# A change to a kernel

A Trainium2 kernel in Tile for eight cores. Each change is traced through the code before it is run; then its result is given, and at the end why.

## The inputs

From the reference program:

~~~python
kernel_name = 'mk_sandwich_d1_jaxref_r4_0ccf14'
_drawn_inputs = setup_float32
def setup_float32(seed: int=0):
    np.random.seed(seed)
    _w = jnp.asarray
    def _L0_attn_setup():
        import jax, jax.numpy as jnp
        import numpy as np
        HIDDEN = 256
        NUM_HEAD = 16
        HEAD_DIM = HIDDEN // NUM_HEAD
        B, S = (2, 512)
        key = jax.random.key(0)
        ks = jax.random.split(key, 9)
        std = 1.0 / np.sqrt(HIDDEN)
        x = jax.random.normal(ks[0], (B, S, HIDDEN), dtype=jnp.float32)
        Wq = jax.random.normal(ks[1], (HIDDEN, HIDDEN), dtype=jnp.float32) * std
        Wk = jax.random.normal(ks[2], (HIDDEN, HIDDEN), dtype=jnp.float32) * std
        Wv = jax.random.normal(ks[3], (HIDDEN, HIDDEN), dtype=jnp.float32) * std
        Wo = jax.random.normal(ks[4], (HIDDEN, HIDDEN), dtype=jnp.float32) * std
        bq = jax.random.normal(ks[5], (HIDDEN,), dtype=jnp.float32) * std
        bk = jax.random.normal(ks[6], (HIDDEN,), dtype=jnp.float32) * std
        bv = jax.random.normal(ks[7], (HIDDEN,), dtype=jnp.float32) * std
        bo = jax.random.normal(ks[8], (HIDDEN,), dtype=jnp.float32) * std
        return {'x': x, 'Wq': Wq, 'bq': bq, 'Wk': Wk, 'bk': bk, 'Wv': Wv, 'bv': bv, 'Wo': Wo, 'bo': bo}
    _L0_attn_in = _L0_attn_setup()
    def _L0_ffn_setup():
        import jax, jax.numpy as jnp
        import numpy as np
        HIDDEN = 256
        INTER = 1024
        key = jax.random.key(0)
        k1, k2, k3, k4, k5 = jax.random.split(key, 5)
        hidden_states = jax.random.normal(k1, (4, 512, HIDDEN), dtype=jnp.float32)
        W1 = jax.random.normal(k2, (HIDDEN, INTER), dtype=jnp.float32) * (1.0 / np.sqrt(HIDDEN))
        b1 = jax.random.normal(k3, (INTER,), dtype=jnp.float32) * 0.02
        W2 = jax.random.normal(k4, (INTER, HIDDEN), dtype=jnp.float32) * (1.0 / np.sqrt(INTER))
        b2 = jax.random.normal(k5, (HIDDEN,), dtype=jnp.float32) * 0.02
        return {'hidden_states': hidden_states, 'W1': W1, 'b1': b1, 'W2': W2, 'b2': b2}
    _L0_ffn_in = _L0_ffn_setup()
    _d = {'L0_attn_x': _L0_attn_in['x'], 'L0_attn_Wq': _L0_attn_in['Wq'], 'L0_attn_bq': _L0_attn_in['bq'], 'L0_attn_Wk': _L0_attn_in['Wk'], 'L0_attn_bk': _L0_attn_in['bk'], 'L0_attn_Wv': _L0_attn_in['Wv'], 'L0_attn_bv': _L0_attn_in['bv'], 'L0_attn_Wo': _L0_attn_in['Wo'], 'L0_attn_bo': _L0_attn_in['bo'], 'L0_ffn_W1': _L0_ffn_in['W1'], 'L0_ffn_b1': _L0_ffn_in['b1'], 'L0_ffn_W2': _L0_ffn_in['W2'], 'L0_ffn_b2': _L0_ffn_in['b2']}
    _x0 = _d['L0_attn_x']
    _d['L0_attn_x'] = jax.random.normal(jax.random.fold_in(jax.random.key(0), 1), (1, 4096, 256), dtype=_x0.dtype)
    del _x0
    return _d
def setup_float32(seed=0):
    import zlib
    import numpy as np
    out = dict(_drawn_inputs(seed))
    spreads = {}
    factors = {'L0_attn_bk': 8.0, 'L0_ffn_b1': 4.787, 'L0_ffn_b2': 3.454}
    for name, (base, spread) in spreads.items():
        noise = np.random.default_rng([zlib.crc32(name.encode()), seed]).standard_normal(out[name].shape)
        drawn = base * np.exp(spread * noise) if base else spread * noise
        out[name] = jnp.asarray(drawn.astype(out[name].dtype))
    for name, factor in factors.items():
        out[name] = (out[name] * factor).astype(out[name].dtype)
    return out
def setup_inputs():
    return {k: jnp.asarray(v).astype(jnp.bfloat16) for k, v in setup_float32(0).items()}
~~~

## The kernel

This version passes the check below.

~~~python
import numpy as np
import concourse.bass as bass
import concourse.tile as tile
from concourse import mybir
BF = mybir.dt.bfloat16
F32 = mybir.dt.float32
ALU = mybir.AluOpType
ACTF = mybir.ActivationFunctionType
NCH = 4
ORDER = [3, 0, 1, 2]
EPS = 1e-5
GROUPS = [list(range(8))]
def input_shard_spec():
    return {}
def _consts():
    import ml_dtypes
    ident = np.eye(128, dtype=np.float32).astype(ml_dtypes.bfloat16)
    p = np.arange(128)
    par = np.stack([(p // 16) % 2 == 0, (p // 16) % 2 == 1], 1).astype(np.float32).astype(ml_dtypes.bfloat16)
    di = np.arange(16)
    mask = np.stack([(8 * di[None, :] + r >= p[:, None]) for r in range(8)], 0)
    mask = mask.transpose(1, 0, 2).astype(np.float32).astype(ml_dtypes.bfloat16)
    return ident, par, mask
DIAG = [
    [(0, 0), (1, 0)],
    [(0, 1), (1, 1), (0, 6)],
    [(0, 2), (1, 2), (0, 4)],
    [(0, 3), (1, 3), (0, 5), (1, 5)],
]
DIAG_HALF = [(1, 4), (1, 6), (0, 7), (1, 7)]
def make_sets(c):
    banks = []
    full = [[(0, t, 0, 128), (1, t, 0, 128)] for t in range(8 * c)]
    diag = [[(b, 8 * c + e, 16 * e, 128 - 16 * e) for b, e in row] for row in [DIAG_HALF] + DIAG]
    for us in (full + diag[1:] + diag[:1] if c == ORDER[0] else diag + full):
        for j in range(4):
            banks.append((j, us, sum(2 * u[3] for u in us)))
    sets, cur = [], []
    for bk_ in banks:
        if len(cur) == 3 or (cur and cur[0][2] != bk_[2]):
            sets.append(cur)
            cur = []
        cur.append(bk_)
    sets.append(cur)
    return sets
def kernel(tc, ins, outs):
    nc = tc.nc
    x = ins["L0_attn_x"]
    out = outs[0]
    ident_np, par_np, mask_np = _consts()
    ident_d = nc.inline_tensor(ident_np, name="c_ident")
    par_d = nc.inline_tensor(par_np, name="c_par")
    mask_d = nc.inline_tensor(mask_np, name="c_mask")
    from contextlib import ExitStack
    with ExitStack() as st:
        cp = st.enter_context(tc.sbuf_pool(name="cp", bufs=1))
        wp = st.enter_context(tc.sbuf_pool(name="wp", bufs=2))
        pp = st.enter_context(tc.sbuf_pool(name="pp", bufs=10))
        ps = st.enter_context(tc.psum_pool(name="ps", bufs=1))
        st.enter_context(tc.manual_schedule())
        xf = x[0]
        xk_v = xf.rearrange("(g i p) d -> g p i d", i=4, p=128)
        xo_v = xf.rearrange("(g r p) d -> g p r d", r=8, p=128)
        xq_v = xf.rearrange("(c p r) d -> c p r d", p=128, r=8)
        xk = [cp.tile([128, 4, 256], BF, name=f"xk{g}") for g in range(2)]
        xo = cp.tile([128, 3, 256], BF, name="xo")
        xq = cp.tile([128, NCH, 256], BF, name="xq")
        ident = cp.tile([128, 128], BF, name="ident")
        wk = cp.tile([128, 2, 256], BF, name="wk")
        wq = cp.tile([128, 2, 256], BF, name="wq")
        wv = cp.tile([128, 2, 256], BF, name="wv")
        bk = cp.tile([128, 2], BF, name="bk")
        par = cp.tile([128, 2], BF, name="par")
        brow = cp.tile([128, 512], BF, name="brow")
        ones0 = cp.tile([128, 512], BF, name="ones0")
        bvB = cp.tile([128, 256], BF, name="bvB")
        mask = cp.tile([128, 16], BF, name="mask")
        epsT = cp.tile([128, 1], F32, name="epsT")
        neghalf = cp.tile([128, 8], F32, name="neghalf")
        scr = cp.tile([128, 2], F32, name="scr")
        c0 = ORDER[0]
        pidA = nc.scalar.partition_id()
        nc.sync.dma_start(out=xk[0][:, 0:1, :], in_=xk_v[0, :, 0:1, :])
        nc.sync.dma_start(out=xk[0][:, 1:4, :], in_=xk_v[0, :, 1:4, :])
        nc.scalar.dma_start(out=xq[:, c0, :].unsqueeze(1), in_=xq_v[c0, :, bass.ds(pidA, 1), :])
        nc.sync.dma_start(out=ident[:], in_=ident_d[:])
        nc.scalar.dma_start(out=xo[:, 0, :].unsqueeze(1), in_=xo_v[1, :, bass.ds(pidA, 1), :])
        nc.sync.dma_start(out=wk[:], in_=ins["L0_attn_Wk"].rearrange("(k p) n -> p k n", p=128))
        nc.sync.dma_start(out=wq[:], in_=ins["L0_attn_Wq"].rearrange("(k p) n -> p k n", p=128))
        nc.vector.memset(epsT[:], EPS)
        nc.vector.memset(brow[:], 0.0)
        nc.vector.memset(ones0[:], 0.0)
        nc.vector.memset(ones0[0:1, :], 1.0)
        nc.sync.dma_start(out=brow[0:1, 0:256], in_=ins["L0_attn_bk"][:].unsqueeze(0))
        nc.sync.dma_start(out=brow[0:1, 256:512], in_=ins["L0_attn_bq"][:].unsqueeze(0))
        nc.sync.dma_start(out=par[:], in_=par_d[:])
        nc.sync.dma_start(out=bk[:], in_=ins["L0_attn_bk"].rearrange("(b p) -> p b", p=128))
        nc.sync.dma_start(out=wv[:], in_=ins["L0_attn_Wv"].rearrange("(k p) n -> p k n", p=128))
        nc.sync.dma_start(out=bvB[:], in_=ins["L0_attn_bv"][:].partition_broadcast(128))
        nc.sync.dma_start(out=xk[1][:], in_=xk_v[1])
        pid = nc.sync.partition_id()
        for G in (1, 2):
            nc.sync.dma_start(out=xo[:, G, :].unsqueeze(1), in_=xo_v[G + 1, :, bass.ds(pid, 1), :])
        for c in ORDER[1:]:
            nc.sync.dma_start(out=xq[:, c, :].unsqueeze(1), in_=xq_v[c, :, bass.ds(pid, 1), :])
        nc.sync.dma_start(out=mask[:].unsqueeze(1), in_=mask_d[:, bass.ds(pid, 1), :])
        V = [cp.tile([128, 4, 16, 32], BF, name=f"V{g}") for g in range(2)]
        KT = [cp.tile([128, 2, 512], BF, name=f"KT{g}") for g in range(2)]
        KVo = [cp.tile([128, 768], BF, name=f"KVo{G}") for G in range(3)]
        KVg = [cp.tile([128, 8, 768], BF, name=f"KVg{G}") for G in range(3)]
        Y = [cp.tile([128, 256], BF, name=f"Y{c}") for c in range(NCH)]
        every = [cp.tile([128, 8, 256], BF, name=f"E{c}") for c in range(NCH)]
        OnT = [cp.tile([128, 16, 32], BF, name=f"OnT{i}") for i in range(2)]
        Qz = {c: cp.tile([128, 2, 2, 128], BF, name=f"Qz{c}") for c in range(NCH)}
        parf = cp.tile([128, 2], F32, name="parf")
        wo = cp.tile([128, 4, 256], BF, name="wo")
        w1 = cp.tile([128, 2, 1024], BF, name="w1")
        w2 = cp.tile([128, 8, 256], BF, name="w2")
        b1p = cp.tile([128, 1024], BF, name="b1p")
        b2p = cp.tile([128, 256], BF, name="b2p")
        def ktile(t, r, b):
            if t < 8:
                return KT[t // 4][r, b, (t % 4) * 128:(t % 4 + 1) * 128]
            return KVg[t // 8 - 1][r, t % 8, b * 128:(b + 1) * 128]
        def vtile(t, head):
            if t < 8:
                return V[t // 4][:, t % 4, head, :]
            return KVg[t // 8 - 1][:, t % 8, 256 + 32 * head:288 + 32 * head]
        def vo(G):
            return KVo[G][:, 256:768].rearrange("p (h d) -> p h d", d=32)
        cc = st.enter_context(tc.collective(
            replica_groups=GROUPS, shared_outs=[k[:] for k in KVg] + [e[:] for e in every], sems=3 + NCH))
        nc.gpsimd.memset(neghalf[:], -0.5)
        nc.gpsimd.memset(vo(0)[:, :, 16:32], 1.0)
        nc.gpsimd.memset(V[0][:, :, :, 16:32], 1.0)
        def rstd(mv, i0, n, tag):
            rs = wp.tile([128, n], F32, tag="rs" + tag, name="rs")
            nc.gpsimd.tensor_scalar(out=rs[:], in0=mv[:, i0:i0 + n, 1], scalar1=EPS, scalar2=None, op0=ALU.add)
            nc.gpsimd.tensor_tensor(out=rs[:], in0=rs[:], in1=neghalf[:, 0:n], op=ALU.pow)
            return rs
        def rstd_sqrt(mv, i0, n, tag):
            rs = wp.tile([128, n], F32, tag="rs" + tag, name="rs")
            nc.scalar.activation(rs[:], mv[:, i0:i0 + n, 1], ACTF.Sqrt, bias=epsT[:])
            return rs
        def bnst(stt, srcs, i0=0):
            for i, src in enumerate(srcs):
                nc.vector.bn_stats(stt[:, i0 + i, :], src)
        def bnag(mv, stt, n, i0=0):
            for i in range(n):
                nc.vector.bn_aggr(mv[:, i0 + i, :], stt[:, i0 + i, :])
        def stats(srcs, mv):
            stt = wp.tile([128, 4, 6], F32, tag="stt", bufs=4, name="stt")
            bnst(stt, srcs)
            bnag(mv, stt, len(srcs))
        def norm(out_, src, mv, rs, i):
            nc.vector.tensor_scalar(out=out_, in0=src, scalar1=mv[:, i, 0:1], scalar2=rs[:, i:i + 1],
                                    op0=ALU.subtract, op1=ALU.mult)
        def mbank():
            return ps.tile([128, 512], F32, tag="m", bufs=1, name="mbank")
        def transposes(dst, xn, n):
            for i in range(n):
                for k in range(2):
                    nc.tensor.transpose(dst[:, k, i * 128:(i + 1) * 128],
                                        xn[:, i, k * 128:(k + 1) * 128], ident[:])
        def vproj(pv, xT, i):
            for k in range(2):
                nc.tensor.matmul(pv, lhsT=xT[:, k, i * 128:(i + 1) * 128], rhs=wv[:, k, :],
                                 start=(k == 0), stop=(k == 1))
        def vevac(dst, pv):
            n = dst.shape[1] if len(dst.shape) == 4 else None
            bv = bvB[:].rearrange("p (h d) -> p h d", d=16)
            if n is None:
                nc.vector.tensor_tensor(out=dst, in0=pv.rearrange("p (h d) -> p h d", d=16), in1=bv, op=ALU.add)
            else:
                nc.vector.tensor_tensor(out=dst, in0=pv.rearrange("p i (h d) -> p i h d", d=16),
                                        in1=bv.unsqueeze(1).to_broadcast([128, n, 16, 16]), op=ALU.add)
        def kproj(pk, xT, b, n0, n):
            for k in range(2):
                nc.tensor.matmul(pk, lhsT=wk[:, k, b * 128:(b + 1) * 128], rhs=xT[:, k, n0:n0 + n],
                                 start=(k == 0), stop=(k == 1))
        def kprojb(pk, xT, n0, n):
            for b in range(2):
                for k in range(2):
                    nc.tensor.matmul(pk[:, b, :], lhsT=wk[:, k, b * 128:(b + 1) * 128], rhs=xT[:, k, n0:n0 + n],
                                     start=(k == 0), stop=False)
                nc.tensor.matmul(pk[:, b, :], lhsT=brow[:, b * 128:(b + 1) * 128], rhs=ones0[:, 0:n],
                                 start=False, stop=True)
        readyK, readyV, readyQ = set(), set(), set()
        def send(G):
            inc = cc.remote_dma_broadcast_einops(KVg[G][:], KVo[G][:], remote_sem=cc.sems[G], repeat="R p f -> S p R f")
            cc.wait_inc(cc.sems[G], inc, acquire=[KVg[G][:]])
            readyK.update(range(8 * G + 8, 8 * G + 16))
            readyV.update(range(8 * G + 8, 8 * G + 16))
        nc.scalar.activation(scr[:, 0:1], epsT[:], ACTF.Sqrt)
        warm = ps.tile([128, 512], F32, tag="o", bufs=1, name="warm")
        def warmup(n):
            for _ in range(n):
                nc.tensor.matmul(warm[:], lhsT=ones0[:, 0:128], rhs=ones0[:], start=True, stop=True)
        warmup(10)
        stA = wp.tile([128, 5, 6], F32, tag="stA", bufs=1, name="stA")
        mvA = wp.tile([128, 4, 2], F32, tag="mvA", bufs=1, name="mvA")
        mvQ = wp.tile([128, 1, 2], F32, tag="mvQ", bufs=1, name="mvQ")
        xnA = wp.tile([128, 2, 256], BF, tag="xnA", bufs=1, name="xnA")
        xnB = wp.tile([128, 3, 256], BF, tag="xnB", bufs=1, name="xnB")
        bnst(stA, [xk[0][:, i, :] for i in range(4)])
        bnag(mvA, stA, 4)
        rsA = rstd_sqrt(mvA, 0, 4, "A")
        nc.vector.bn_stats(stA[:, 4, :], xq[:, c0, :])
        nc.vector.bn_aggr(mvQ[:, 0, :], stA[:, 4, :])
        rsQ = rstd_sqrt(mvQ, 0, 1, "Q")
        nc.scalar.activation(scr[:, 1:2], rsQ[:], ACTF.Exp)
        nc.vector.reciprocal(rsA[:], rsA[:])
        norm(xnA[:, 0, :], xk[0][:, 0, :], mvA, rsA, 0)
        nc.vector.reciprocal(rsQ[:], rsQ[:])
        norm(xnA[:, 1, :], xq[:, c0, :], mvQ, rsQ, 0)
        norm(xnB[:, 0, :], xk[0][:, 1, :], mvA, rsA, 1)
        SA = ps.tile([128, 3, 512], F32, tag="s", bufs=2, name="SA")
        SB = ps.tile([128, 3, 512], F32, tag="s", bufs=2, name="SB")
        ptA = SA[:, 0, :].bitcast(BF)[:, 0:512].rearrange("p (k f) -> p k f", k=2)
        transposes(ptA, xnA, 2)
        xTA = wp.tile([128, 2, 256], BF, tag="xTA", bufs=1, name="xTA")
        nc.vector.tensor_copy(xTA[:], ptA)
        pkA = SA[:, 1, 0:256].rearrange("p (b f) -> p b f", b=2)
        pqA = SA[:, 2, 0:256].rearrange("p (b f) -> p b f", b=2)
        for b in range(2):
            for k in range(2):
                nc.tensor.matmul(pqA[:, b, :], lhsT=wq[:, k, b * 128:(b + 1) * 128], rhs=xTA[:, k, 128:256],
                                 start=(k == 0), stop=False)
            nc.tensor.matmul(pqA[:, b, :], lhsT=brow[:, 256 + b * 128:384 + b * 128], rhs=ones0[:, 0:128],
                             start=False, stop=True)
        kprojb(pkA, xTA, 0, 128)
        for i in (1, 2):
            norm(xnB[:, i, :], xk[0][:, 1 + i, :], mvA, rsA, 1 + i)
        nc.gpsimd.tensor_copy(parf[:], par[:])
        nc.scalar.activation(Qz[c0][:, 0, :, :], pqA, ACTF.Copy, scale=parf[:, 0:1])
        nc.vector.tensor_scalar(out=Qz[c0][:, 1, :, :], in0=pqA, scalar1=parf[:, 1:2], scalar2=None, op0=ALU.mult)
        nc.scalar.copy(KT[0][:, :, 0:128], pkA)
        readyK.add(0)
        readyQ.add(c0)
        def prologue_B():
            ptB = SB[:, 0, :].bitcast(BF)[:, 0:768].rearrange("p (k f) -> p k f", k=2)
            transposes(ptB, xnB, 3)
            xTB = wp.tile([128, 2, 384], BF, tag="xTB", bufs=1, name="xTB")
            nc.vector.tensor_copy(xTB[:], ptB)
            for b in range(2):
                kproj(SB[:, 1 + b, 0:384], xTB, b, 0, 384)
                nc.vector.tensor_scalar(out=KT[0][:, b, 128:512], in0=SB[:, 1 + b, 0:384], scalar1=bk[:, b:b + 1],
                                        scalar2=None, op0=ALU.add)
            readyK.update((1, 2, 3))
            return xTB
        def background(xTB):
            mvC = wp.tile([128, 5, 2], F32, tag="mvC", bufs=1, name="mvC")
            stC = wp.tile([128, 5, 6], F32, tag="stC", bufs=1, name="stC")
            xnC1 = wp.tile([128, 2, 256], BF, tag="xnC1", bufs=1, name="xnC1")
            xnC2 = wp.tile([128, 3, 256], BF, tag="xnC2", bufs=1, name="xnC2")
            src = [xo[:, 0, :]] + [xk[1][:, i, :] for i in range(4)]
            bnst(stC, src[0:2])
            bnag(mvC, stC, 2)
            rsC1 = rstd(mvC, 0, 2, "C1")
            bnst(stC, src[2:5], 2)
            bnag(mvC, stC, 3, 2)
            rsC2 = rstd(mvC, 2, 3, "C2")
            for i in range(2):
                norm(xnC1[:, i, :], src[i], mvC, rsC1, i)
            mbV = ps.tile([128, 512], F32, tag="o", bufs=1, name="mbV")
            pv = mbV[:].rearrange("p (i n) -> p i n", i=2)
            vproj(pv[:, 0, :], xTA, 0)
            vproj(pv[:, 1, :], xTB, 0)
            vevac(V[0][:, 0:2, :, 0:16], pv)
            readyV.update((0, 1))
            yield
            pt = mbank()[:].bitcast(BF)[:, 0:512].rearrange("p (k f) -> p k f", k=2)
            transposes(pt, xnC1, 2)
            xTC1 = wp.tile([128, 2, 256], BF, tag="xTC1", bufs=1, name="xTC1")
            nc.vector.tensor_copy(xTC1[:], pt)
            for i in range(3):
                nc.vector.tensor_scalar(out=xnC2[:, i, :], in0=src[2 + i], scalar1=mvC[:, 2 + i, 0:1],
                                        scalar2=rsC2[:, i:i + 1], op0=ALU.subtract, op1=ALU.mult)
            yield
            pkt = mbank()
            pk = pkt[:].rearrange("p (b f) -> p b f", b=2)
            kprojb(pk, xTC1, 0, 256)
            pvt = ps.tile([128, 512], F32, tag="o", bufs=1, name="pvt")
            pv = pvt[:].rearrange("p (i n) -> p i n", i=2)
            for i in range(2):
                vproj(pv[:, i, :], xTC1, i)
            nc.vector.tensor_copy(KVo[0][:, 0:256].rearrange("p (b f) -> p b f", b=2), pk[:, :, 0:128])
            vevac(vo(0)[:, :, 0:16], pv[:, 0, :])
            send(0)
            nc.vector.tensor_copy(KT[1][:, :, 0:128], pk[:, :, 128:256])
            readyK.add(4)
            nc.gpsimd.memset(V[1][:, :, :, 16:32], 1.0)
            pt = mbank()[:].bitcast(BF)[:, 0:768].rearrange("p (k f) -> p k f", k=2)
            transposes(pt, xnC2, 3)
            xTC2 = wp.tile([128, 2, 384], BF, tag="xTC2", bufs=1, name="xTC2")
            nc.vector.tensor_copy(xTC2[:], pt)
            yield
            pk = mbank()
            kproj(pk[:, 0:384], xTC2, 0, 0, 384)
            nc.vector.tensor_scalar(out=KT[1][:, 0, 128:512], in0=pk[:, 0:384], scalar1=bk[:, 0:1],
                                    scalar2=None, op0=ALU.add)
            pk = ps.tile([128, 512], F32, tag="o", bufs=1, name="pk2")
            kproj(pk[:, 0:384], xTC2, 1, 0, 384)
            vevac(V[1][:, 0, :, 0:16], pv[:, 1, :])
            readyV.add(4)
            nc.vector.tensor_scalar(out=KT[1][:, 1, 128:512], in0=pk[:, 0:384], scalar1=bk[:, 1:2],
                                    scalar2=None, op0=ALU.add)
            readyK.update((5, 6, 7))
            yield
            pv = mbank()[:].rearrange("p (i n) -> p i n", i=2)
            for i in range(2):
                vproj(pv[:, i, :], xTB, 1 + i)
            vevac(V[0][:, 2:4, :, 0:16], pv)
            readyV.update((2, 3))
            yield
            mvD = wp.tile([128, 2, 2], F32, tag="mvD", bufs=1, name="mvD")
            xnD = wp.tile([128, 2, 256], BF, tag="xnD", bufs=1, name="xnD")
            stats([xo[:, 1 + i, :] for i in range(2)], mvD)
            rsD = rstd(mvD, 0, 2, "D")
            yield
            pv = mbank()[:].rearrange("p (i n) -> p i n", i=2)
            for i in range(2):
                vproj(pv[:, i, :], xTC2, i)
            vevac(V[1][:, 1:3, :, 0:16], pv)
            readyV.update((5, 6))
            for G in (1, 2):
                nc.gpsimd.memset(vo(G)[:, :, 16:32], 1.0)
            for i in range(2):
                norm(xnD[:, i, :], xo[:, 1 + i, :], mvD, rsD, i)
            yield
            mb = mbank()
            pt = mb[:].bitcast(BF)[:, 0:512].rearrange("p (k f) -> p k f", k=2)
            transposes(pt, xnD, 2)
            xTD = wp.tile([128, 2, 256], BF, tag="xTD", bufs=1, name="xTD")
            vproj(mb[:, 256:512], xTC2, 2)
            nc.vector.tensor_copy(xTD[:], pt)
            vevac(V[1][:, 3, :, 0:16], mb[:, 256:512])
            readyV.add(7)
            yield
            pk = mbank()[:].rearrange("p (b f) -> p b f", b=2)
            for b in range(2):
                kproj(pk[:, b, :], xTD, b, 0, 256)
            for b in range(2):
                for G in (1, 2):
                    nc.vector.tensor_scalar(out=KVo[G][:, b * 128:(b + 1) * 128],
                                            in0=pk[:, b, (G - 1) * 128:G * 128], scalar1=bk[:, b:b + 1],
                                            scalar2=None, op0=ALU.add)
            yield
            pv = mbank()[:].rearrange("p (i n) -> p i n", i=2)
            for i in range(2):
                vproj(pv[:, i, :], xTD, i)
            for G in (1, 2):
                vevac(vo(G)[:, :, 0:16], pv[:, G - 1, :])
                send(G)
            yield
            late_loads()
            cs = ORDER[1:]
            mv = wp.tile([128, 3, 2], F32, tag="mvq", bufs=1, name="mvq")
            xn = wp.tile([128, 3, 256], BF, tag="xnq", bufs=1, name="xnq")
            stats([xq[:, c, :] for c in cs], mv)
            rs = rstd(mv, 0, 3, "q")
            yield
            for i, c in enumerate(cs):
                norm(xn[:, i, :], xq[:, c, :], mv, rs, i)
            yield
            pt = mbank()[:].bitcast(BF)[:, 0:768].rearrange("p (k f) -> p k f", k=2)
            transposes(pt, xn, 3)
            xT = wp.tile([128, 2, 384], BF, tag="xTq", bufs=1, name="xTq")
            nc.vector.tensor_copy(xT[:], pt)
            yield
            for b in range(2):
                pq = mbank()
                for k in range(2):
                    nc.tensor.matmul(pq[:, 0:384], lhsT=wq[:, k, b * 128:(b + 1) * 128], rhs=xT[:, k, :],
                                     start=(k == 0), stop=False)
                nc.tensor.matmul(pq[:, 0:384], lhsT=brow[:, 256 + b * 128:384 + b * 128], rhs=ones0[:, 0:384],
                                 start=False, stop=True)
                for i, c in enumerate(cs):
                    for q in range(2):
                        nc.vector.tensor_scalar(out=Qz[c][:, q, b, :], in0=pq[:, i * 128:(i + 1) * 128],
                                                scalar1=parf[:, q:q + 1], scalar2=None, op0=ALU.mult)
                yield
                yield
            readyQ.update(cs)
        def late_loads():
            nc.gpsimd.memset(wo[:], 0.0)
            for i in range(2):
                nc.gpsimd.memset(OnT[i][:, :, 16:32], 0.0)
                nc.gpsimd.memset(OnT[i][:, :, 16:17], 1.0)
            nc.gpsimd.memset(b1p[:], 0.0)
            nc.gpsimd.memset(b2p[:], 0.0)
            wo_v = ins["L0_attn_Wo"].rearrange("(b j q d) n -> j b d q n", b=2, j=4, q=2)
            for j in range(4):
                for b in range(2):
                    nc.sync.dma_start(out=wo[32 * j:32 * j + 16, 2 * b:2 * b + 2, :], in_=wo_v[j, b])
            nc.sync.dma_start(out=wo[16:17, 0, :], in_=ins["L0_attn_bo"][:].unsqueeze(0))
            nc.sync.dma_start(out=w1[:], in_=ins["L0_ffn_W1"].rearrange("(k p) n -> p k n", p=128))
            nc.sync.dma_start(out=w2[:], in_=ins["L0_ffn_W2"].rearrange("(k p) n -> p k n", p=128))
            nc.sync.dma_start(out=b1p[0:1, :], in_=ins["L0_ffn_b1"][:].unsqueeze(0))
            nc.sync.dma_start(out=b2p[0:1, :], in_=ins["L0_ffn_b2"][:].unsqueeze(0))
        def scores(c, s):
            S = ps.tile([128, 3, 512], F32, tag="s", bufs=2, name="S")
            offs = [0] * len(s)
            nu = max(len(us) for _, us, _ in s)
            assert c in readyQ
            for k in range(nu):
                for i, (j, us, _) in enumerate(s):
                    if k >= len(us):
                        continue
                    b, t, q0, w = us[k]
                    assert t in readyK, t
                    r = slice(32 * j, 32 * j + 32)
                    nc.tensor.matmul(
                        S[:, i, offs[i]:offs[i] + 2 * w],
                        lhsT=ktile(t, r, b),
                        rhs=Qz[c][r, :, b, q0:q0 + w],
                        start=True, stop=True, tile_position=(32 * j, 0))
                    offs[i] += 2 * w
            return S
        def exps(c, s, S):
            w = s[0][2]
            P = pp.tile([128, 3, 512], BF, tag="P", name="P")
            nc.scalar.activation(P[:, 0:len(s), 0:w], S[:, 0:len(s), 0:w], ACTF.Exp, scale=0.25)
            i = 0
            while i < len(s):
                us = s[i][1]
                n = 1
                while i + n < len(s) and s[i + n][1] == us:
                    n += 1
                off = 0
                runs = []
                for b, t, q0, w_ in us:
                    if t < 8 * c:
                        off += 2 * w_
                        continue
                    if runs and runs[-1][2] == w_:
                        runs[-1][1] += 2
                    else:
                        runs.append([off, 2, w_])
                    off += 2 * w_
                for o, cnt, w_ in runs:
                    ap = P[:, i:i + n, o:o + cnt * w_].rearrange("p n (m w) -> p n m w", w=w_)[:, :, :, 0:16]
                    nc.vector.tensor_tensor(
                        out=ap, in0=ap,
                        in1=mask[:].unsqueeze(1).unsqueeze(1).to_broadcast([128, n, cnt, 16]),
                        op=ALU.mult)
                i += n
            return P
        OTs, started = {}, set()
        def pv_row(c, row, last):
            if c not in OTs:
                OTs[c] = ps.tile([128, 4, 128], F32, tag="o", bufs=1, name="OT")
            OT = OTs[c]
            off = 0
            for b, t, q0, w in row[0][2]:
                assert t in readyV, t
                for q in range(2):
                    for j, (P, i, us) in enumerate(row):
                        nc.tensor.matmul(
                            OT[32 * j:32 * j + 32, 2 * b + q, q0:q0 + w],
                            lhsT=vtile(t, 8 * b + 2 * j + q),
                            rhs=P[:, i, off + q * w:off + (q + 1) * w],
                            start=((c, j) not in started), stop=last,
                            tile_position=(0, 32 * j), skip_group_check=True)
                        started.add((c, j))
                off += 2 * w
        nfront = [0]
        def front(c, OT):
            ot = wp.tile([128, 16, 32], F32, tag="ot", name="ot")
            nc.vector.transpose(out=ot[:].rearrange("p b d -> p (b d)"), in_=OT[:].rearrange("p g q -> p (g q)"))
            rc = wp.tile([128, 16], F32, tag="rc", name="rc")
            nc.vector.reciprocal(rc[:], ot[:, :, 16])
            onT = OnT[nfront[0] % 2]
            nfront[0] += 1
            nc.vector.tensor_tensor(out=onT[:, :, 0:16], in0=ot[:, :, 0:16],
                                    in1=rc[:].unsqueeze(2).to_broadcast([128, 16, 16]), op=ALU.mult)
            On = wp.tile([128, 4, 128], BF, tag="On", name="On")
            nc.vector.transpose(out=On[:].rearrange("p g q -> p (g q)"), in_=onT[:].rearrange("p b d -> p (b d)"))
            return On
        def epilogue_gen(c, On, tail):
            if tail:
                S1 = ps.tile([128, 3, 512], F32, tag="s", bufs=2, name="S1")
                S2 = ps.tile([128, 3, 512], F32, tag="s", bufs=2, name="S2")
                wm = mbank()
                tb = {"a": S1[:, 0, :], "t": S1[:, 1, :], "f0": S2[:, 0, :], "f1": S2[:, 1, :], "g": S2[:, 2, :]}
                def bank(name):
                    return tb[name]
                def warm_(n):
                    for _ in range(n):
                        nc.tensor.matmul(wm[:], lhsT=ones0[:, 0:128], rhs=ones0[:], start=True, stop=True)
                nc.scalar.activation(scr[:, 0:1], epsT[:], ACTF.Sqrt)
            else:
                def bank(name):
                    return mbank()[:]
                def warm_(n):
                    pass
            def rs_of(mv):
                if not tail:
                    return rstd(mv, 0, 1, "e")
                return rstd_sqrt(mv, 0, 1, "e")
            def rs_fin(rs):
                if tail:
                    nc.vector.reciprocal(rs[:], rs[:])
            def ln_res(p, res, out_):
                mv = wp.tile([128, 1, 2], F32, tag="mve", name="mve")
                stats([p], mv)
                rs = rs_of(mv)
                pm = wp.tile([128, 256], F32, tag="pm", name="pm")
                nc.vector.tensor_scalar(out=pm[:], in0=p, scalar1=mv[:, 0, 0:1], scalar2=None, op0=ALU.subtract)
                rs_fin(rs)
                nc.vector.scalar_tensor_tensor(out=out_, in0=pm[:], scalar=rs[:, 0:1], in1=res,
                                               op0=ALU.mult, op1=ALU.add)
            warm_(8)
            yield
            yield
            pa = bank("a")[:, 0:256]
            for g in range(4):
                nc.tensor.matmul(pa, lhsT=On[:, g, :], rhs=wo[:, g, :], start=(g == 0), stop=(g == 3))
            x1 = wp.tile([128, 256], F32, tag="x1", name="x1")
            ln_res(pa, xq[:, c, :], x1[:])
            mv = wp.tile([128, 1, 2], F32, tag="mve", name="mve")
            stats([x1[:]], mv)
            rs = rs_of(mv)
            rs_fin(rs)
            hn = wp.tile([128, 1, 256], BF, tag="hn", name="hn")
            norm(hn[:, 0, :], x1[:], mv, rs, 0)
            warm_(11)
            for _ in range(4):
                yield
            pt = bank("t").bitcast(BF)[:, 0:256].rearrange("p (k f) -> p k f", k=2)
            transposes(pt, hn, 1)
            hT = wp.tile([128, 2, 128], BF, tag="hT", name="hT")
            nc.vector.tensor_copy(hT[:], pt)
            if not tail:
                yield
                yield
            a1 = wp.tile([128, 8, 128], BF, tag="a1", name="a1")
            pfs = {}
            def ffn1_bias(h):
                pfs[h] = bank(f"f{h}").rearrange("p (m q) -> p m q", q=128)
                for m in range(4):
                    mm = 4 * h + m
                    nc.tensor.matmul(pfs[h][:, m, :], lhsT=b1p[:, mm * 128:(mm + 1) * 128], rhs=ones0[:, 0:128],
                                     start=(m == 0), stop=False, skip_group_check=True)
            if tail:
                ffn1_bias(0)
                ffn1_bias(1)
            for h in range(2):
                if not tail:
                    ffn1_bias(h)
                pf = pfs[h]
                for m in range(4):
                    mm = 4 * h + m
                    for k in range(2):
                        nc.tensor.matmul(pf[:, m, :], lhsT=w1[:, k, mm * 128:(mm + 1) * 128],
                                         rhs=hT[:, k, :], start=False, stop=(m == 3 and k == 1),
                                         skip_group_check=True)
                    if m == 1 and not tail:
                        yield
                    if m % 2 == 1:
                        if tail and m == 1:
                            nc.scalar.activation(a1[:, mm - 1:mm + 1, :], pf[:, m - 1:m + 1, :], ACTF.Relu)
                        elif tail:
                            nc.vector.tensor_scalar(out=a1[:, mm - 1:mm + 1, :], in0=pf[:, m - 1:m + 1, :],
                                                    scalar1=0.0, scalar2=None, op0=ALU.max)
                if not tail:
                    nc.vector.tensor_scalar(out=a1[:, 4 * h:4 * h + 4, :], in0=pf, scalar1=0.0, scalar2=None,
                                            op0=ALU.max)
                    yield
            pg = bank("g")[:, 0:256]
            nc.tensor.matmul(pg, lhsT=ones0[:, 0:128], rhs=b2p[:], start=True, stop=False)
            for m in range(8):
                nc.tensor.matmul(pg, lhsT=a1[:, m, :], rhs=w2[:, m, :], start=False, stop=(m == 7))
                if m == 3:
                    yield
            ln_res(pg, x1[:], Y[c][:])
            inc = cc.remote_dma_broadcast_einops(every[c][:], Y[c][:], remote_sem=cc.sems[3 + c],
                                                 repeat="R p f -> S p R f")
            cc.wait_inc(cc.sems[3 + c], inc, acquire=[every[c][:]])
            nc.sync.dma_start(
                out=out[0].rearrange("(c p r) d -> c p r d", p=128, r=8)[c], in_=every[c][:])
            yield
        allsets = []
        for c in ORDER:
            L = make_sets(c)
            allsets += [(c, s, i == len(L) - 1) for i, s in enumerate(L)]
        N = len(allsets)
        S = {0: scores(allsets[0][0], allsets[0][1])}
        xTB = prologue_B()
        bgs = [background(xTB)]
        banks, rows = [], []
        hold = -1
        def bg_step():
            while bgs:
                try:
                    next(bgs[0])
                    return
                except StopIteration:
                    bgs.pop(0)
        for n in range(N):
            c, s, last = allsets[n]
            if n + 1 < N:
                c1, s1, _ = allsets[n + 1]
                while c1 not in readyQ or any(u[1] not in readyK for b_ in s1 for u in b_[1]):
                    print("forced", n)
                    bg_step()
                S[n + 1] = scores(c1, s1)
            P = exps(c, s, S.pop(n))
            avail = 0
            for i, r_ in enumerate(rows):
                if r_[3] + (1 if any(u[3] < 128 or u[1] >= 8 * r_[0] for u in r_[1][0][2]) else 0) < n:
                    avail = i + 1
                else:
                    break
            for i, (j, us, _) in enumerate(s):
                banks.append((P, i, us))
                if len(banks) == 4:
                    rows.append((c, banks, last and i == len(s) - 1, n))
                    banks = []
            bg_step()
            if n == N - 1:
                avail = len(rows)
            if n >= hold and (avail >= 3 or n == N - 1 or (avail and rows[avail - 1][2])):
                for _ in range(avail):
                    c_, row, last_, _ = rows.pop(0)
                    while any(u[1] not in readyV for u in row[0][2]):
                        print("forcedV", n)
                        bg_step()
                    pv_row(c_, row, last_)
                    if last_:
                        bgs.append(epilogue_gen(c_, front(c_, OTs[c_]), n == N - 1))
                        hold = n + 2
                        break
        while bgs:
            bg_step()
~~~

## The check

Each version is built for the chip and then run in the instruction-level simulator with its race detector on. The run must end, and the outputs must be finite and agree with the reference within bounds. A version can fail by a data race, a semaphore race, a deadlock, NaN or inf, wrong values, a read of memory that it has not written, or a refusal by the build. The simulator fills memory that was never written with NaN and refuses most reads of bytes that still belong to an earlier tile. Tile gives a tile its slot at its first write; tiles of one tag take their slots in the order in which the code first writes them, while other ready work may be reordered; a deadlock over slots is found when the kernel is built.

## Change 1, to the kernel above

~~~diff
--- before.py
+++ after.py
@@ -116,6 +116,7 @@
         wo = cp.tile([128, 4, 256], BF, name="wo")
         w1 = cp.tile([128, 2, 1024], BF, name="w1")
         w2 = cp.tile([128, 8, 256], BF, name="w2")
+        zeros = cp.tile([128, 32], BF, name="zeros")
         b1p = cp.tile([128, 1024], BF, name="b1p")
         b2p = cp.tile([128, 256], BF, name="b2p")
         def ktile(t, r, b):
@@ -133,6 +134,17 @@
         nc.gpsimd.memset(neghalf[:], -0.5)
         nc.gpsimd.memset(vo(0)[:, :, 16:32], 1.0)
         nc.gpsimd.memset(V[0][:, :, :, 16:32], 1.0)
+        nc.gpsimd.memset(b1p[:], 0.0)
+        nc.gpsimd.memset(wo[:], 0.0)
+        nc.gpsimd.tensor_copy(parf[:], par[:])
+        nc.gpsimd.memset(V[1][:, :, :, 16:32], 1.0)
+        for G in (1, 2):
+            nc.gpsimd.memset(vo(G)[:, :, 16:32], 1.0)
+        for i in range(2):
+            nc.gpsimd.memset(OnT[i][:, :, 16:32], 0.0)
+            nc.gpsimd.memset(OnT[i][:, :, 16:17], 1.0)
+        nc.gpsimd.memset(b2p[:], 0.0)
+        nc.gpsimd.memset(zeros[:], 0.0)
         def rstd(mv, i0, n, tag):
             rs = wp.tile([128, n], F32, tag="rs" + tag, name="rs")
             nc.gpsimd.tensor_scalar(out=rs[:], in0=mv[:, i0:i0 + n, 1], scalar1=EPS, scalar2=None, op0=ALU.add)
@@ -208,7 +220,7 @@
         nc.vector.bn_stats(stA[:, 4, :], xq[:, c0, :])
         nc.vector.bn_aggr(mvQ[:, 0, :], stA[:, 4, :])
         rsQ = rstd_sqrt(mvQ, 0, 1, "Q")
-        nc.scalar.activation(scr[:, 1:2], rsQ[:], ACTF.Exp)
+        nc.scalar.activation(scr[:, 1:2], epsT[:], ACTF.Exp)
         nc.vector.reciprocal(rsA[:], rsA[:])
         norm(xnA[:, 0, :], xk[0][:, 0, :], mvA, rsA, 0)
         nc.vector.reciprocal(rsQ[:], rsQ[:])
@@ -218,6 +230,7 @@
         SB = ps.tile([128, 3, 512], F32, tag="s", bufs=2, name="SB")
         ptA = SA[:, 0, :].bitcast(BF)[:, 0:512].rearrange("p (k f) -> p k f", k=2)
         transposes(ptA, xnA, 2)
+        warmup(2)
         xTA = wp.tile([128, 2, 256], BF, tag="xTA", bufs=1, name="xTA")
         nc.vector.tensor_copy(xTA[:], ptA)
         pkA = SA[:, 1, 0:256].rearrange("p (b f) -> p b f", b=2)
@@ -231,15 +244,15 @@
         kprojb(pkA, xTA, 0, 128)
         for i in (1, 2):
             norm(xnB[:, i, :], xk[0][:, 1 + i, :], mvA, rsA, 1 + i)
-        nc.gpsimd.tensor_copy(parf[:], par[:])
+        ptB = SB[:, 0, :].bitcast(BF)[:, 0:768].rearrange("p (k f) -> p k f", k=2)
+        transposes(ptB, xnB, 3)
+        warmup(1)
         nc.scalar.activation(Qz[c0][:, 0, :, :], pqA, ACTF.Copy, scale=parf[:, 0:1])
         nc.vector.tensor_scalar(out=Qz[c0][:, 1, :, :], in0=pqA, scalar1=parf[:, 1:2], scalar2=None, op0=ALU.mult)
         nc.scalar.copy(KT[0][:, :, 0:128], pkA)
         readyK.add(0)
         readyQ.add(c0)
         def prologue_B():
-            ptB = SB[:, 0, :].bitcast(BF)[:, 0:768].rearrange("p (k f) -> p k f", k=2)
-            transposes(ptB, xnB, 3)
             xTB = wp.tile([128, 2, 384], BF, tag="xTB", bufs=1, name="xTB")
             nc.vector.tensor_copy(xTB[:], ptB)
             for b in range(2):
@@ -289,7 +302,6 @@
             send(0)
             nc.vector.tensor_copy(KT[1][:, :, 0:128], pk[:, :, 128:256])
             readyK.add(4)
-            nc.gpsimd.memset(V[1][:, :, :, 16:32], 1.0)
             pt = mbank()[:].bitcast(BF)[:, 0:768].rearrange("p (k f) -> p k f", k=2)
             transposes(pt, xnC2, 3)
             xTC2 = wp.tile([128, 2, 384], BF, tag="xTC2", bufs=1, name="xTC2")
@@ -323,8 +335,6 @@
                 vproj(pv[:, i, :], xTC2, i)
             vevac(V[1][:, 1:3, :, 0:16], pv)
             readyV.update((5, 6))
-            for G in (1, 2):
-                nc.gpsimd.memset(vo(G)[:, :, 16:32], 1.0)
             for i in range(2):
                 norm(xnD[:, i, :], xo[:, 1 + i, :], mvD, rsD, i)
             yield
@@ -383,12 +393,6 @@
                 yield
             readyQ.update(cs)
         def late_loads():
-            nc.gpsimd.memset(wo[:], 0.0)
-            for i in range(2):
-                nc.gpsimd.memset(OnT[i][:, :, 16:32], 0.0)
-                nc.gpsimd.memset(OnT[i][:, :, 16:17], 1.0)
-            nc.gpsimd.memset(b1p[:], 0.0)
-            nc.gpsimd.memset(b2p[:], 0.0)
             wo_v = ins["L0_attn_Wo"].rearrange("(b j q d) n -> j b d q n", b=2, j=4, q=2)
             for j in range(4):
                 for b in range(2):
@@ -452,6 +456,10 @@
                 OTs[c] = ps.tile([128, 4, 128], F32, tag="o", bufs=1, name="OT")
             OT = OTs[c]
             off = 0
+            if (c, 0) in started:
+                for _ in range(1):
+                    nc.tensor.matmul(OT[0:32, :, :].rearrange("p g q -> p (g q)"), lhsT=zeros[:], rhs=ones0[:],
+                                     start=False, stop=False, tile_position=(0, 0), skip_group_check=True)
             for b, t, q0, w in row[0][2]:
                 assert t in readyV, t
                 for q in range(2):
@@ -482,7 +490,9 @@
                 S1 = ps.tile([128, 3, 512], F32, tag="s", bufs=2, name="S1")
                 S2 = ps.tile([128, 3, 512], F32, tag="s", bufs=2, name="S2")
                 wm = mbank()
-                tb = {"a": S1[:, 0, :], "t": S1[:, 1, :], "f0": S2[:, 0, :], "f1": S2[:, 1, :], "g": S2[:, 2, :]}
+                S3 = ps.tile([128, 512], F32, tag="o", bufs=1, name="S3")
+                tb = {"a": S1[:, 0, :], "t": S1[:, 1, :], "f0": S1[:, 2, :], "f1": S2[:, 0, :], "f2": S2[:, 1, :],
+                      "f3": S2[:, 2, :], "g": S3[:]}
                 def bank(name):
                     return tb[name]
                 def warm_(n):
@@ -510,7 +520,7 @@
                 rs_fin(rs)
                 nc.vector.scalar_tensor_tensor(out=out_, in0=pm[:], scalar=rs[:, 0:1], in1=res,
                                                op0=ALU.mult, op1=ALU.add)
-            warm_(8)
+            warm_(6)
             yield
             yield
             pa = bank("a")[:, 0:256]
@@ -535,37 +545,36 @@
                 yield
                 yield
             a1 = wp.tile([128, 8, 128], BF, tag="a1", name="a1")
+            nq = 4 if tail else 2
+            mq = 8 // nq
             pfs = {}
             def ffn1_bias(h):
-                pfs[h] = bank(f"f{h}").rearrange("p (m q) -> p m q", q=128)
-                for m in range(4):
-                    mm = 4 * h + m
+                pfs[h] = bank(f"f{h}")[:, 0:mq * 128].rearrange("p (m q) -> p m q", q=128)
+                for m in range(mq):
+                    mm = mq * h + m
                     nc.tensor.matmul(pfs[h][:, m, :], lhsT=b1p[:, mm * 128:(mm + 1) * 128], rhs=ones0[:, 0:128],
                                      start=(m == 0), stop=False, skip_group_check=True)
             if tail:
-                ffn1_bias(0)
-                ffn1_bias(1)
-            for h in range(2):
+                for h in range(nq):
+                    ffn1_bias(h)
+            for h in range(nq):
                 if not tail:
                     ffn1_bias(h)
                 pf = pfs[h]
-                for m in range(4):
-                    mm = 4 * h + m
+                for m in range(mq):
+                    mm = mq * h + m
                     for k in range(2):
                         nc.tensor.matmul(pf[:, m, :], lhsT=w1[:, k, mm * 128:(mm + 1) * 128],
-                                         rhs=hT[:, k, :], start=False, stop=(m == 3 and k == 1),
+                                         rhs=hT[:, k, :], start=False, stop=(m == mq - 1 and k == 1),
                                          skip_group_check=True)
                     if m == 1 and not tail:
                         yield
-                    if m % 2 == 1:
-                        if tail and m == 1:
-                            nc.scalar.activation(a1[:, mm - 1:mm + 1, :], pf[:, m - 1:m + 1, :], ACTF.Relu)
-                        elif tail:
-                            nc.vector.tensor_scalar(out=a1[:, mm - 1:mm + 1, :], in0=pf[:, m - 1:m + 1, :],
-                                                    scalar1=0.0, scalar2=None, op0=ALU.max)
+                dst = a1[:, mq * h:mq * (h + 1), :]
+                if tail and h % 2 == 0:
+                    nc.scalar.activation(dst, pf, ACTF.Relu)
+                else:
+                    nc.vector.tensor_scalar(out=dst, in0=pf, scalar1=0.0, scalar2=None, op0=ALU.max)
                 if not tail:
-                    nc.vector.tensor_scalar(out=a1[:, 4 * h:4 * h + 4, :], in0=pf, scalar1=0.0, scalar2=None,
-                                            op0=ALU.max)
                     yield
             pg = bank("g")[:, 0:256]
             nc.tensor.matmul(pg, lhsT=ones0[:, 0:128], rhs=b2p[:], start=True, stop=False)
@@ -589,7 +598,7 @@
         xTB = prologue_B()
         bgs = [background(xTB)]
         banks, rows = [], []
-        hold = -1
+        hold = 5
         def bg_step():
             while bgs:
                 try:
@@ -620,8 +629,9 @@
             bg_step()
             if n == N - 1:
                 avail = len(rows)
-            if n >= hold and (avail >= 3 or n == N - 1 or (avail and rows[avail - 1][2])):
-                for _ in range(avail):
+            if n >= hold:
+                take = avail if n == N - 1 else min(avail, 1 if len(rows) < 5 else 2)
+                for _ in range(take):
                     c_, row, last_, _ = rows.pop(0)
                     while any(u[1] not in readyV for u in row[0][2]):
                         print("forcedV", n)
~~~

### Trace

1. Hunks in order.
   - New SBUF tile `zeros` [128,32] BF.
   - GpSimd fills move to the top: `b1p`, `wo`, `parf`, `V[1]`, `vo(1)`, `vo(2)`, `OnT`, `b2p`, plus `zeros`.
   - The `Exp` table touch reads `epsT` instead of `rsQ`.
   - `warmup(2)` and `warmup(1)` write `warm` (tag "o").
   - The `ptB` transposes into `SB` (tag "s") move ahead of `scores` of set 0.
   - Old memsets go.
   - `pv_row` gains a zero matmul into `OT[0:32]`.
   - The tail epilogue gets `S3` (tag "o") and four FFN1 pieces.
   - `warm_(8)` becomes `warm_(6)`.
   - `hold = 5`, and a new `take` rule pops rows.

2. Moved fills: does each come before its first reader, and after the tile exists?
   - `V`, `KVo`, `OnT`, `parf`, `wo`, `b1p`, `b2p` and `zeros` are all created above the block, and `vo` is defined above it.
   - `parf` copies `par`, whose `dma_start(out=par[:]...)` is traced earlier, so Tile sees the RAW.
   - The DMAs into `wo`, `b1p` and `b2p` stay in `late_loads`, after the memsets in trace order, so the WAW runs the right way round.
   - `OnT` columns 16:32 and then 16:17 are written on the same engine and partitions, before `front` writes 0:16.
   - All operands are SBUF, so GpSimd may touch them. Among these fills the only external wait is the `par` load, which depends on nothing from GpSimd.

3. `Exp` on `epsT`: `epsT` is memset to 1e-5 before, and `scr[:, 1:2]` has no numeric reader. It closes here.

4. Tag "o" (one bank): could `warm` be written after its successor owns the slot? Both new `warmup` calls are traced before `S = {0: scores(...)}`, and `mbV` is first written in `background`, later. Order of first writes: `warm`, `mbV`, `pvt`, `pk2`, then OT. With `hold = 5`, OT is first written at n=5. The background steps at n=0..3 trace `mbV` (n=0), `pvt` (n=2) and `pk2` (n=3), so OT follows `pk2` and no inversion appears.

5. Tag "s" (two slots of three banks): the first-write order was SA, S0, SB and is now SA, SB, S0.
   - S0 needs SA's slot. SA's last readers are the two `Qz[c0]` evacuations and `nc.scalar.copy(KT[0][:, :, 0:128], pkA)`, all traced before S0 and needing only earlier PE work and `parf`.
   - The PE queue runs the `ptB` transposes, then S0, then `kproj` into SB banks 1 and 2. The transposes need `xnB[:, 1..2]`, normalised on VectorE just above. `xTB` needs `ptB` only.
   - S1 needs SB free. Its last readers are the `KT[0][:, b, 128:512]` adds, traced in `prologue_B` before S1. S2 needs S0, read by `exps` at n=0, traced before S2 at n=1.
   - No cycle. `ptB` takes 768 bf16 = 1536 bytes, inside one bank. `prologue_B` reads it as a closure and never assigns it.

6. Zero matmul: `lhsT=zeros[:]` [128,32], `rhs=ones0[:]` [128,512], output 32 partitions × 512 fp32, one bank, tile position (0,0). This matches the geometry of the j=0 value matmuls. The product is exactly 0.
   - Does `start=False` damage anything? For c=3 the first row writes g=0..3 with w=128, so all 512 columns have their bits set and 0 is added.
   - For c=0,1,2 the first row is `DIAG_HALF`: (1,4) columns 64:128, (1,6), (0,7), (1,7). The other columns of quadrant 0 have clear bits after the first `start=True`. The Trainium skill's PSUM page says a matmul without the clear flag overwrites where the bit is clear and adds where it is set. Those columns become 0 with bits set, and later rows add onto 0 instead of overwriting, with the same sum.
   - Old bank contents therefore never enter. Quadrants 1..3 are untouched, and the guard `(c, 0) in started` skips the first row, so the clear happens first. PE writes stay in issue order.

7. Row scheduling: does the later drain overrun the ten P slots?
   - For c=3 a set holds 3 banks and a row 4. Rows complete at n=1,2,3,5,6,7,9,10,11.
   - n=5: rows 0..3 are present, avail 3, `len(rows)` 4, take 1 (row 0). n=6: row 1. n=7: row 2, with four present beforehand. n=8: row 3. n=9: row 4. n=10: row 5. n=11: row 6. The backlog shrinks, since one row per step exceeds 3/4.
   - P of set 10 reuses set 0, read by row 0 at n=5, traced earlier. The second slot's readers are rows 0 and 1, done at n=6. No slot wait points at a later-traced reader.

8. Chunk ends.
   - Set counts: c=3 has 112 banks of width 512 (38 sets) and 4 half banks (2 sets), 40 in all. c=0 has 2+6=8, c=1 has 2+16=18, c=2 has 2+27=29. N=95.
   - c=3's last row completes at n=39, passes its extra-step test at n=41 and pops, giving hold 43. c=0 rows pop at n=43,45,46,47,49, giving hold 51. c=1's last row completes at n=65 and pops about n=66, giving hold about 68.
   - At n=94 the condition `n >= hold` holds, `take = avail = len(rows)`, and only c=2 rows remain, so the `break` after the last drops nothing. The tail flag `n == N - 1` is met only there.

9. Epilogues: about 14 steps each, so they run roughly n=42–55, 56–69 and 70–83, in list order. `On` has two slots: c=1's at n=66 needs c=3's, read at about n=44. `OnT` alternates with the same margin. `background` has ended long before n=39, so `readyQ` holds c=0 in time.

10. FFN1 split. Non-tail: `nq=2`, `mq=4`, a 512-wide mbank, same sequence as before, `dst` = `a1[:, 4h:4h+4]`. Tail: `nq=4`, `mq=2`, columns 0:256 of banks f0..f3.
    - h=0: mm 0,1. h=1: mm 2,3. h=3: mm 6,7. All eight are covered.
    - The bias with m=0 starts, m=1 finds clear bits and overwrites, and the weight matmuls then accumulate.
    - f0 is S1 bank 2, and "a" and "t" are banks 0 and 1, so its clear touches neither. ScalarE reads f0 and f2, VectorE f1 and f3, all different banks, each read after its matmuls by Tile's dependency.

11. `S3` in tag "o": its first write is the `pg` bias matmul, after `front` has transposed the last OT, so the slot frees. `wm` is the sole later mbank. PSUM stays at 6+1+1 = 8 banks. SBUF grows by one 64-byte row tile.

12. Weighing: the riskiest access is the zero accumulation into partly unwritten OT columns. It closes on the `start=((c, j) not in started)` clear followed by overwrite or add of exact 0. Next is the SB-before-S0 order, closed by SA's readers being traced ahead of S0. No fault was found, so the forecast is that the version should pass, with the residual doubt in builder checks not printed.

Verdict before the run: it passes the check (chance of passing: 90 in 100).

### Result

The version passed the check.

## Why change 1 passed

A near version deadlocked:

~~~text
concourse.bass_interp.DeadlockException: Deadlock detected!
Tile OT_379 (needed by I-380, InstMatmult from kernel.py::467) is waiting for a slot of tag 'o' of pool 'ps' (bufs=1); all of that tag's slots are held by pvt_360.
If the tiles on a line above must be live at the same time, raise bufs= for their tag or give some of them another tag.
Core 0, ins I-381, InstMatmult from kernel.py::467 deadlocked waiting for instruction I-380, InstMatmult from kernel.py::467 to start in instruction I-381
Core 0, ins I-382, InstMatmult from kernel.py::467 deadlocked waiting for instruction I-380, InstMatmult from kernel.py::467 to start in instruction I-382
[cut]
~~~

From that version to this one:

~~~diff
--- before.py
+++ after.py
@@ -243,9 +243,9 @@
                              start=False, stop=True)
         kprojb(pkA, xTA, 0, 128)
+        for i in (1, 2):
+            norm(xnB[:, i, :], xk[0][:, 1 + i, :], mvA, rsA, 1 + i)
         ptB = SB[:, 0, :].bitcast(BF)[:, 0:768].rearrange("p (k f) -> p k f", k=2)
         transposes(ptB, xnB, 3)
         warmup(1)
-        for i in (1, 2):
-            norm(xnB[:, i, :], xk[0][:, 1 + i, :], mvA, rsA, 1 + i)
         nc.scalar.activation(Qz[c0][:, 0, :, :], pqA, ACTF.Copy, scale=parf[:, 0:1])
         nc.vector.tensor_scalar(out=Qz[c0][:, 1, :, :], in0=pqA, scalar1=parf[:, 1:2], scalar2=None, op0=ALU.mult)
@@ -599,5 +599,5 @@
         bgs = [background(xTB)]
         banks, rows = [], []
-        hold = -1
+        hold = 5
         def bg_step():
             while bgs:
~~~

The tightest place is tag 'o', with `bufs=1`. `hold = 5` keeps it right.

`background` first writes `pvt` in its third step (n=2). That tile's last reader, `vevac(V[1][:, 0, :, 0:16], pv[:, 1, :])`, is traced in the fourth step (n=3). `pk2` takes the slot in that step too, and its one reader is traced there. With `hold = 5`, `OT` is first written at n=5, after all of them.

The near version had `hold = -1`. The new `take` rule pops a single available row. Row 0 completes at n=1 and is available at n=2, so `OT`'s first write was traced right after that third step. The message says exactly this: OT_379 waits for tag 'o', held by pvt_360. The rest of the cycle is likely this: `pvt`'s last `vevac` sits on VectorE behind the `KT[1]` add, which reads a `kproj` queued on TensorE behind the stuck matmul.

The kernel before change 1 also had `hold = -1`; there `avail >= 3` delayed the first pop to n=4.

The other differing lines put the `ptB` transposes before `norm` wrote `xnB[:, 1:3, :]`. That would read unwritten bytes (not run: the build stopped first).

The rule, from the message and the check's text: a one-slot tile must have its last reader able to run before its successor's first write.

On a chip. No chip run of this version is shown, and a pass in the simulator leaves that open.

The trace in hindsight. The forecast was right. Step 4 decided it: `pvt` at n=2, `pk2` at n=3, `OT` at n=5 all recount correctly. It gives only first-write order and never names `pvt`'s late reader, the `vevac` traced at n=3, which is what makes n=2 too early. Step 5 closes the second near fault with "normalised on VectorE just above". Step 7's pops and step 8's 40, 8, 18 and 29 sets also recount.

Step 10's list leaves out h=2 (mm 4 and 5), but its count of eight holds.

Step 12 ranks the zero accumulation as the riskiest access and leaves out the `OT` slot. The pass settles, for the simulator, its doubt about unprinted builder checks.

To carry over. When a change replaces a threshold that delayed a tile's first write in a `bufs=1` tag, find the loop trip at which the new rule first writes that tile, and check that the last reader of every earlier tile of that tag is traced before it, or is at least able to run before it.
